# A change to a kernel

A Trainium2 kernel in Tile for eight cores. Each change is traced through the code before it is run; then its result is given, and at the end why.

## The inputs

From the reference program:

~~~python
kernel_name = 'mk_decoder_postln_d1_seqx_r4_041e54'
~~~

The reference program's inputs, by name, type and shape, before any split over the cores:

~~~text
x: bfloat16 [64, 128, 256]
ctx_1024: bfloat16 [64, 128, 256]
L0_attn_w_in: bfloat16 [768, 256]
L0_attn_w_out: bfloat16 [256, 256]
L0_xattn_Wq: bfloat16 [256, 256]
L0_xattn_bq: bfloat16 [256]
L0_xattn_Wk: bfloat16 [256, 256]
L0_xattn_bk: bfloat16 [256]
L0_xattn_Wv: bfloat16 [256, 256]
L0_xattn_bv: bfloat16 [256]
L0_xattn_Wo: bfloat16 [256, 256]
L0_xattn_bo: bfloat16 [256]
L0_ffn_Wr: bfloat16 [256, 8]
L0_ffn_br: bfloat16 [8]
L0_ffn_W1: bfloat16 [8, 256, 1024]
L0_ffn_b1: bfloat16 [8, 1024]
L0_ffn_W2: bfloat16 [8, 1024, 256]
L0_ffn_b2: bfloat16 [8, 256]
~~~

## The kernel

This version passes the check below. Parts that the changes do not touch are left out, as marked.

~~~python
import math
import concourse.bass as bass
from concourse import mybir
from concourse.masks import make_identity
BF = mybir.dt.bfloat16
F32 = mybir.dt.float32
I32 = mybir.dt.int32
U32 = mybir.dt.uint32
AF = mybir.ActivationFunctionType
ALU = mybir.AluOpType
AX = mybir.AxisListType
GRP = [list(range(8))]
CAP = 1229
NST = 10
GUARD_LO, GUARD_HI = 1e-25, 1e25
ALL = ("core_a", "core_b", "hbm")
def input_shard_spec():
    return {
        "x": (ALL, None, None),
        "ctx_1024": (ALL, None, None),
        "L0_ffn_W1": (ALL, None, None),
        "L0_ffn_b1": (ALL, None),
        "L0_ffn_W2": (ALL, None, None),
        "L0_ffn_b2": (ALL, None),
    }
class Ops:
    XLAT = 0.22
    PACE = 2.3
    SLAT = {"P": 0.0, "A": 0.0, "D": 0.06, "G": 0.06}
    def __init__(self, pool, slots):
        self.pool = pool
        self.slots = slots
        self.ops = {}
        self.order = []
        self.pace = {}
    def add(self, name, eng, deps, fn, acq=None, uses=None, last=True, rel=0.0, lat=0.0):
        self.ops[name] = dict(name=name, eng=eng, deps=list(deps), fn=fn, acq=acq, uses=uses, last=last, rel=rel, lat=lat)
        self.order.append(name)
    def run(self):
        ops, names = self.ops, self.order
        idx = {n: k for k, n in enumerate(names)}
        succ = {n: [] for n in names}
        for n in names:
            for d in ops[n]["deps"]:
                succ[d].append(n)
        prio = {}
        def pr(n):
            if n not in prio:
                prio[n] = min(ops[n]["eng"].values()) + ops[n]["lat"] + max([self.XLAT + pr(m) for m in succ[n]], default=0.0)
                nx = self.pace.get(n)
                if nx is not None:
                    prio[n] = max(prio[n], self.PACE + pr(nx))
            return prio[n]
        for n in names:
            pr(n)
        free = {"A": 0.0, "D": 0.0, "P": 0.0, "G": 0.0}
        res = {tag: {k: 0.0 for k in range(n)} for tag, n in self.slots.items()}
        held, done, bank_of, tiles = {}, {}, {}, {}
        todo = set(names)
        while todo:
            best = None
            for n in todo:
                o = ops[n]
                if any(d not in done for d in o["deps"]):
                    continue
                slot_t = 0.0
                if o["acq"]:
                    fr = res[o["acq"]]
                    if not fr:
                        continue
                    slot = min(fr, key=lambda k: fr[k])
                    slot_t = fr[slot]
                for e, dur in o["eng"].items():
                    t = max(free[e], o["rel"], slot_t)
                    for d in o["deps"]:
                        td, ed = done[d]
                        t = max(t, td + (self.SLAT[e] if ed == e else self.XLAT))
                    key = (round(t / 0.15), -prio[n], t + dur, idx[n])
                    if best is None or key < best[0]:
                        best = (key, n, e, t, dur)
            _, n, e, t, dur = best
            o = ops[n]
            todo.discard(n)
            arg = None
            if o["acq"]:
                fr = res[o["acq"]]
                slot = min(fr, key=lambda k: fr[k])
                del fr[slot]
                bank_of[n] = (o["acq"], slot)
                tag = o["acq"] + str(slot)
                arg = lambda shape, dt, tag=tag: self.pool.tile(shape, dt, name="ps_" + tag, tag=tag, bufs=1)
            elif o["uses"]:
                arg = tiles[o["uses"]]
            tiles[n] = o["fn"](e, arg)
            free[e] = t + dur
            done[n] = (t + dur + o["lat"], e)
            if o["uses"] and o["last"]:
                kind, slot = bank_of[o["uses"]]
                res[kind][slot] = t + dur + self.XLAT
        self.length = max(t for t, _ in done.values())
def kernel(tc, ins, outs):
    nc = tc.nc
    out = outs[0]
    V, S, T, G = nc.vector, nc.scalar, nc.tensor, nc.gpsimd
    import contextlib
    es = contextlib.ExitStack()
    with es:
        const = es.enter_context(tc.sbuf_pool(name="const", bufs=1))
        big = es.enter_context(tc.sbuf_pool(name="big", bufs=1))
        wk = es.enter_context(tc.sbuf_pool(name="wk", bufs=3))
        sm = es.enter_context(tc.sbuf_pool(name="sm", bufs=4))
        att_es = contextlib.ExitStack()
        att = att_es.enter_context(tc.sbuf_pool(name="att", bufs=1))
        psa = att_es.enter_context(tc.psum_pool(name="psa", bufs=1))
        dram = es.enter_context(tc.tile_pool(name="dram", bufs=1, space=bass.MemoryType.DRAM))
        def load(name, shape, ap, eng=nc.sync, dt=BF, pool=const):
            t = pool.tile(shape, dt, name=name)
            eng.dma_start(out=t[:], in_=ap)
            return t
        x_sb = const.tile([128, 8, 256], BF, name="x_sb")
        win = const.tile([128, 6, 256], BF, name="win")
        win_d = ins["L0_attn_w_in"][:, :].rearrange("(a p) e -> p a e", p=128)
        nc.sync.dma_start(out=x_sb[:, 0:4], in_=ins["x"][0:4, :, :].rearrange("b s d -> s b d"))
        nc.scalar.dma_start(out=win[:, 0:4], in_=win_d[:, 0:4])
        nc.sync.dma_start(out=win[:, 4:6], in_=win_d[:, 4:6])
        nc.sync.dma_start(out=x_sb[:, 4:8], in_=ins["x"][4:8, :, :].rearrange("b s d -> s b d"))
        wout = load("wout", [128, 2, 256], ins["L0_attn_w_out"][:, :].rearrange("(a p) e -> p a e", p=128))
        c_sb = load("c_sb", [128, 8, 256], ins["ctx_1024"][:, :, :].rearrange("b s d -> s b d"))
        junk = const.tile([128, 512], BF, name="junk")
        V.memset(junk[:], 0.0)
        dk = const.tile([128, 128], F32, name="dk")
        G.iota(dk[:], pattern=[[-1, 128]], base=0, channel_multiplier=1, allow_small_or_imprecise_dtypes=True)
        pidx = const.tile([128, 1], I32, name="pidx")
        G.iota(pidx[:], pattern=[[0, 1]], base=0, channel_multiplier=1)
        five = const.tile([128, 1], F32, name="five")
        V.memset(five[:], 5.0)
        dkm = const.tile([128, 128], F32, name="dkm")
        V.tensor_scalar(out=dkm[:], in0=dk[:], scalar1=0.0, scalar2=-100000.0, op0=ALU.is_gt, op1=ALU.mult)
        V.tensor_tensor(out=dkm[:], in0=dkm[:], in1=dk[:], op=ALU.add)
        E = const.tile([128, 4, 4, 128], BF, name="E")
        for i in range(4):
            for c in range(4):
                h = (c // 2) * 8 + 2 * i + (c % 2)
                sl = 2.0 ** (-0.5 * (h + 1))
                S.activation(out=E[:, i, c, :], in_=dkm[:], func=AF.Exp, scale=sl, bias=five[:] if h == 0 else 0.0)
        ident = const.tile([128, 128], BF, name="ident")
        make_identity(nc, ident[:])
        par_i = const.tile([128, 1], I32, name="par_i")
        V.tensor_scalar(out=par_i[:], in0=pidx[:], scalar1=4, scalar2=1, op0=ALU.logical_shift_right, op1=ALU.bitwise_and)
        modd = const.tile([128, 1], F32, name="modd")
        V.tensor_copy(out=modd[:], in_=par_i[:])
        mev = const.tile([128, 1], F32, name="mev")
        V.tensor_scalar(out=mev[:], in0=modd[:], scalar1=-1.0, scalar2=1.0, op0=ALU.mult, op1=ALU.add)
        pf = const.tile([128, 1], F32, name="pf")
        V.tensor_copy(out=pf[:], in_=pidx[:])
        mhalf = const.tile([128, 1], F32, name="mhalf")
        V.memset(mhalf[:], -0.5)
        ones = const.tile([128, 128], BF, name="ones")
        V.memset(ones[:], 1.0)
        bq_row = const.tile([128, 256], BF, name="bq_row")
        brow = const.tile([128, 256], BF, name="brow")
        b2_row = const.tile([128, 256], BF, name="b2_row")
        br_row = const.tile([128, 8], BF, name="br_row")
        va = att.tile([128, 8, 16, 17], BF, name="va")
        va2 = att.tile([128, 8, 16, 17], BF, name="va2")
# ... lines 166 to 169 left out
        trim = const.tile([128, 128], BF, name="trim")
        V.memset(trim[:], -1.0)
        G.affine_select(out=trim[:], in_=trim[:], pattern=[[-1, 128]], compare_op=ALU.is_ge, fill=0.0, base=0, channel_multiplier=1)
        zt = const.tile([128, 256], BF, name="zt")
        G.memset(zt[:], 0.0)
        TT_ = 16
        ioe = const.tile([128, 8, 8], F32, name="ioe")
        G.iota(ioe[:], pattern=[[0, 8], [1, 8]], base=0, channel_multiplier=0, allow_small_or_imprecise_dtypes=True)
        ioc = const.tile([128, 64], BF, name="ioc")
        G.iota(ioc[:], pattern=[[1, 64]], base=0, channel_multiplier=0, allow_small_or_imprecise_dtypes=True)
        th0 = const.tile([128, TT_], F32, name="th0")
        G.iota(th0[:], pattern=[[1, TT_]], base=0, channel_multiplier=0, allow_small_or_imprecise_dtypes=True)
        ioA = const.tile([128, NST, 64], BF, name="ioA")
        G.iota(ioA[:], pattern=[[128, NST], [0, 64]], base=-8192, channel_multiplier=0, allow_small_or_imprecise_dtypes=True)
        ioB = const.tile([128, 128, 16], BF, name="ioB")
        G.iota(ioB[:], pattern=[[1, 128], [0, 16]], base=0, channel_multiplier=0, allow_small_or_imprecise_dtypes=True)
        eps = const.tile([128, 1], F32, name="eps")
        G.memset(eps[:], 1e-5)
        ones32 = const.tile([128, 128], F32, name="ones32")
        G.memset(ones32[:], 1.0)
        zz = const.tile([128, 128], F32, name="zz")
        G.memset(zz[:], 0.0)
        tvec = const.tile([128, 1], F32, name="tvec")
        m16 = const.tile([128, TT_], F32, name="m16")
        b2bc = const.tile([128, 256], F32, name="b2bc")
        W = {}
# ... lines 196 to 208 left out
        bke = const.tile([128, 2], F32, name="bke")
        bko = const.tile([128, 2], F32, name="bko")
        b1f = const.tile([128, 8], F32, name="b1f")
        yall = dram.tile([NST * 1024 + 128, 256], BF, name="yall")
        nc.sync.dma_start(out=yall[NST * 1024:, :], in_=zt[:])
        winT = const.tile([128, 2, 768], BF, name="winT")
        woutT = const.tile([128, 2, 256], BF, name="woutT")
        xT = att.tile([128, 2, 1024], BF, name="xT")
        cT = att.tile([128, 2, 1024], BF, name="cT")
        qe = att.tile([128, 2, 1024], BF, name="qe")
        qo = att.tile([128, 2, 1024], BF, name="qo")
        kT = att.tile([128, 2, 1024], BF, name="kT")
        q2 = att.tile([128, 2, 1024], BF, name="q2")
        k2e = att.tile([128, 2, 1024], BF, name="k2e")
        k2o = att.tile([128, 2, 1024], BF, name="k2o")
        x1b = att.tile([128, 8, 256], BF, name="x1b")
        x2b = big.tile([128, 8, 256], BF, name="x2b")
        rcpt = big.tile([128, 2, 8, 16], F32, name="rcpt")
        rcp = {1: rcpt[:, 0], 2: rcpt[:, 1]}
        lg = big.tile([128, 8, 8], F32, name="lg")
        mx = big.tile([128, 8, 8], F32, name="mx")
        mi = big.tile([128, 8, 8], U32, name="mi")
# ... lines 231 to 234 left out
        wv2_ap = lambda et: W["Wv"][:, et, :]
        ops = Ops(psa, {"b": 4, "s": 2})
        add = ops.add
        EV = {"A": 0.05, "D": 0.07}
        def evac(name, ps_op, cols, f, deps=(), engs="AD", bf=False, last=True):
            d = {"A": 0.06 + cols * 0.00083, "D": 0.07 + cols * (0.00052 if bf else 0.00103)}
            add(name, {e: d[e] for e in engs}, [ps_op] + list(deps), f, uses=ps_op, last=last)
        def cpy(e, dst, s_):
            (S.copy if e == "A" else V.tensor_copy)(out=dst, in_=s_)
        def scl(e, dst, s_, m):
            if e == "A":
                S.activation(out=dst, in_=s_, func=AF.Copy, scale=m)
            else:
                V.tensor_scalar(out=dst, in0=s_, scalar1=m, scalar2=None, op0=ALU.mult)
        def trans(name, srcs, deps, dst, rel=0.0):
            n = len(srcs)
            def f(e, bank):
                t = bank([128, n, 128], BF)
                for k_, s_ in enumerate(srcs):
                    T.transpose(t[:, k_, :], s_(), ident[:])
                return t
            add(name + ".p", {"P": 0.08 * n}, deps, f, acq="b", rel=rel)
            evac(name, name + ".p", n * 128, lambda e, t: cpy(e, dst(), t[:].rearrange("p a q -> p (a q)")), bf=True)
        def proj(name, hf, ft, w_ap, srcT, deps):
            def f(e, bank):
                t = bank([128, 512], F32)
                for et in range(2):
                    T.matmul(t[:], lhsT=w_ap(et, ft), rhs=srcT[:, et, hf * 512:hf * 512 + 512], start=(et == 0), stop=(et == 1))
                return t
            add(name, {"P": 0.5}, deps, f, acq="b")
        def projv(name, b0, w_ap, srcT, va_, deps):
            def f(e, bank):
                t = bank([128, 2, 256], F32)
                for bb in range(2):
                    for et in range(2):
                        T.matmul(t[:, bb, :], lhsT=srcT[:, et, (b0 + bb) * 128:(b0 + bb + 1) * 128], rhs=w_ap(et), start=(et == 0), stop=(et == 1))
                return t
            add(name + ".p", {"P": 0.5}, deps, f, acq="b")
            evac(name, name + ".p", 512, lambda e, t: cpy(e, va_[:, b0:b0 + 2, :, 0:16], t[:].rearrange("p b (h d) -> p b h d", d=16)))
# ... lines 274 to 296 left out
        def fbk(e, _):
            V.tensor_scalar(out=bke[:], in0=bcol["bk"][:], scalar1=mev[:], scalar2=None, op0=ALU.mult)
            V.tensor_scalar(out=bko[:], in0=bcol["bk"][:], scalar1=modd[:], scalar2=None, op0=ALU.mult)
        add("bk", {"D": 0.2}, [], fbk, rel=14.0)
        def kbias(e, dst, s_, m, bias):
            if e == "A":
                S.activation(out=dst, in_=s_, func=AF.Identity, scale=m, bias=bias)
            else:
                V.tensor_scalar(out=dst, in0=s_, scalar1=m, scalar2=bias, op0=ALU.mult, op1=ALU.add)
        for hf in range(2):
            sl = slice(hf * 512, hf * 512 + 512)
# ... lines 308 to 314 left out
        def fbrow_p(e, bank):
            t = bank([128, 256], F32)
            for a_ in range(2):
                T.matmul(t[0:1, :], lhsT=bcol["bv"][:, a_:a_ + 1], rhs=W["Wo"][:, a_, :], start=(a_ == 0), stop=(a_ == 1))
            return t
        add("brow.p", {"P": 0.25}, [], fbrow_p, acq="b", rel=16.0)
        add("brow", {"D": 0.34}, ["brow.p"], lambda e, t: V.tensor_tensor(out=brow[0:1, :], in0=t[0:1, :], in1=bo_row[:], op=ALU.add), uses="brow.p")
        def fmisc(e, _):
            V.tensor_copy(out=b1f[:], in_=b1c[:])
            ti = sm.tile([128, 1], I32, name="ti")
            V.tensor_scalar(out=ti[:], in0=pidx[:], scalar1=3, scalar2=None, op0=ALU.logical_shift_right)
            V.tensor_copy(out=tvec[:], in_=ti[:])
            V.tensor_scalar(out=m16[:], in0=th0[:], scalar1=tvec[:], scalar2=None, op0=ALU.is_equal)
            V.tensor_scalar(out=th0[:], in0=th0[:], scalar1=1.0 / 16, scalar2=None, op0=ALU.mult)
        add("b1", {"D": 0.6}, ["brow"], fmisc, rel=20.0)
        def fb2_p(e, bank):
            t = bank([128, 256], F32)
            T.matmul(t[:], lhsT=ones[:], rhs=b2_row[:], start=True, stop=True)
            return t
        add("b2.p", {"P": 0.15}, ["b1"], fb2_p, acq="b", rel=22.0)
        evac("b2", "b2.p", 256, lambda e, t: cpy(e, b2bc[:], t[:]))
        st = {}
        for u in range(16):
# ... lines 338 to 341 left out
            def fS(e, bank, u=u, hf=0, layer=layer, tok=tok):
                t = bank([128, 2, 4, 128], F32)
                for c in range(4):
                    for ii in range(2):
# ... lines 346 to 350 left out
                        else:
                            l_, r_ = (k2e, k2o)[par][rows, ft, tok], q2[rows, ft, tok]
                        T.matmul(t[:, ii, c, :], lhsT=l_, rhs=r_, start=True, stop=True)
                return t
            def fexp(e, t, u=u, hf=0, layer=layer):
                if hf == 0:
                    st[u]["P"] = att.tile([128, 4, 4, 128], BF, name="P", bufs=4)
                S.activation(out=st[u]["P"][:, hf * 2:hf * 2 + 2], in_=t[:], func=AF.Exp, scale=0.25 if layer == 1 else 1.0)
            def fem(e, _, u=u, hf=0):
                if hf == 0:
                    st[u]["P2"] = att.tile([128, 4, 4, 128], BF, name="P2", bufs=3)
                s_ = slice(hf * 2, hf * 2 + 2)
                V.tensor_tensor(out=st[u]["P2"][:, s_], in0=st[u]["P"][:, s_], in1=E[:, s_], op=ALU.mult)
            for hf in range(2):
                if layer == 1:
                    sd = [f"k{hs}0", f"k{hs}1", f"qo{hs}0", f"qo{hs}1"]
                else:
                    sd = [f"k2o{hs}0", f"k2o{hs}1", f"q2.{b}"]
                if u + hf > 0:
                    sd.append(f"S{u}.0" if hf else f"S{u - 1}.1")
                add(f"S{u}.{hf}", {"P": 0.5}, sd, lambda e, bank, hf=hf, f=fS: f(e, bank, hf=hf), acq="s")
                xd_ = [f"S{u}.{hf}"]
                if u + hf > 0:
                    xd_.append(f"X{u}.0" if hf else f"X{u - 1}.1")
                if hf == 0 and u >= 4:
                    xd_ += [f"C{u - 4}"]
                add(f"X{u}.{hf}", {"A": 0.904}, xd_, lambda e, t, hf=hf, f=fexp: f(e, t, hf=hf), uses=f"S{u}.{hf}")
                if layer == 1:
                    add(f"M{u}.{hf}", {"D": 0.61}, [f"X{u}.{hf}"] + ([f"M{u}.0"] if hf else [f"C{u - 3}"] if u >= 3 else []), lambda e, _, hf=hf, f=fem: f(e, _, hf=hf))
            pd = [(f"M{u}." if layer == 1 else f"X{u}.") + str(hf) for hf in range(2)]
            def fC(e, bank, u=u, b=b, layer=layer):
                t = bank([128, 16, 17], F32)
                P_ = st[u]["P2" if layer == 1 else "P"]
                for i in range(4):
                    for c in range(4):
                        h = (c // 2) * 8 + 2 * i + (c % 2)
                        T.matmul(t[:, h, :], lhsT=P_[:, i, c, :], rhs=(va if layer == 1 else va2)[:, b, h, :], start=True, stop=True)
                return t
            add(f"C{u}", {"P": 0.45}, pd + [("va" if layer == 1 else "vb") + str(b // 2 * 2)] + ([f"T{u - 4}.p", f"E{u - 4}"] if u >= 4 else []), fC, acq="b")
            def fnorm(e, t, u=u, b=b, layer=layer):
                rc = rcp[layer]
                V.reciprocal(out=rc[:, b, :], in_=t[:, :, 16])
                st[u]["cx"] = wk.tile([128, 16, 16], BF, name="cx", bufs=4)
                V.tensor_tensor(out=st[u]["cx"][:], in0=t[:, :, 0:16], in1=rc[:, b, :].unsqueeze(2).broadcast_to([128, 16, 16]), op=ALU.mult)
            add(f"N{u}", {"D": 0.63}, [f"C{u}"], fnorm, uses=f"C{u}")
            def cxa(a, u=u):
                return st[u]["cx"][:].rearrange("p h d -> p (h d)")[:, a * 128:(a + 1) * 128]
            def cxd(u=u):
                st[u]["cxT"] = wk.tile([128, 2, 128], BF, name="cxT", bufs=4)
                return st[u]["cxT"][:].rearrange("p a q -> p (a q)")
            trans(f"T{u}", [lambda f=cxa: f(0), lambda f=cxa: f(1)], [f"N{u}"], cxd)
            def fE(e, bank, u=u, b=b, layer=layer):
                t = bank([128, 256], F32)
                T.matmul(t[:], lhsT=ident[:], rhs=(x_sb if layer == 1 else x1b)[:, b, :], start=True, stop=False)
                if layer == 2:
                    T.matmul(t[:], lhsT=ones[:], rhs=brow[:], start=False, stop=False)
                for et in range(2):
                    T.matmul(t[:], lhsT=st[u]["cxT"][:, et, :], rhs=(woutT if layer == 1 else W["Wo"])[:, et, :], start=False, stop=(et == 1))
                return t
            add(f"E{u}", {"P": 0.45}, [f"T{u}", "woutT" if layer == 1 else "brow"] + ([f"F{u - 4}"] if u >= 4 else []), fE, acq="b")
            def fst(e, t, u=u):
                s_ = sm.tile([128, 6], F32, name="st")
                V.bn_stats(out=s_[:], in_=t[:])
                mv = sm.tile([128, 2], F32, name="mv")
                V.bn_aggr(out=mv[:], in_=s_[:])
                st[u]["mv"] = mv
            add(f"L{u}", {"D": 0.53}, [f"E{u}"], fst, uses=f"E{u}", last=False)
            def frs(e, _, u=u):
                rs = sm.tile([128, 1], F32, name="rs")
                G.tensor_scalar(out=rs[:], in0=st[u]["mv"][:, 1:2], scalar1=1e-5, scalar2=None, op0=ALU.add)
                G.tensor_tensor(out=rs[:], in0=rs[:], in1=mhalf[:], op=ALU.pow)
                st[u]["rs"] = rs
            add(f"R{u}", {"G": 0.8}, [f"L{u}"], frs)
            def fln(e, t, u=u, b=b, layer=layer):
                V.tensor_scalar(out=(x1b if layer == 1 else x2b)[:, b, :], in0=t[:], scalar1=st[u]["mv"][:, 0:1], scalar2=st[u]["rs"][:], op0=ALU.subtract, op1=ALU.mult)
            add(f"Y{u}", {"D": 0.46}, [f"R{u}", f"E{u}"], fln, uses=f"E{u}")
            def xna(a, b=b, layer=layer):
                return (x1b if layer == 1 else x2b)[:, b, a * 128:(a + 1) * 128]
            def xnd(u=u):
                st[u]["xnT"] = wk.tile([128, 2, 128], BF, name="xnT", bufs=4)
                return st[u]["xnT"][:].rearrange("p a q -> p (a q)")
            trans(f"U{u}", [lambda f=xna: f(0), lambda f=xna: f(1)], [f"Y{u}"], xnd)
            def fF(e, bank, u=u, layer=layer):
                xnT = st[u]["xnT"]
                t = bank([128, 256], F32)
                if layer == 1:
                    for ft in range(2):
                        fs = slice(ft * 128, (ft + 1) * 128)
                        T.matmul(t[:, fs], lhsT=bq_row[:, fs], rhs=ones[:], start=True, stop=False)
                        for et in range(2):
                            T.matmul(t[:, fs], lhsT=W["Wq"][:, et, fs], rhs=xnT[:, et, :], start=False, stop=(et == 1))
                else:
                    T.matmul(t[:, 0:8], lhsT=ones[:], rhs=br_row[:], start=True, stop=False)
                    for et in range(2):
                        T.matmul(t[:, 0:8], lhsT=xnT[:, et, :], rhs=wr[:, et, :], start=False, stop=(et == 1))
                return t
            add(f"F{u}", {"P": 0.4 if layer == 1 else 0.1}, [f"U{u}"], fF, acq="b")
            if layer == 1:
                evac(f"q2.{b}", f"F{u}", 256, lambda e, t, tok=tok: cpy(e, q2[:, :, tok], t[:].rearrange("p (f t) -> p f t", f=2)))
            else:
                def flg(e, t, b=b):
                    V.tensor_copy(out=lg[:, b, :], in_=t[:, 0:8])
                    V.max(out=mx[:, b, :], in_=lg[:, b, :])
                    V.max_index(out=mi[:, b, :], in_max=mx[:, b, :], in_values=lg[:, b, :])
                add(f"Z{u}", {"D": 0.5}, [f"F{u}"], flg, uses=f"F{u}")
        for u in range(15):
            for f_ in ("S%d.0", "S%d.1", "X%d.0", "X%d.1", "C%d", "N%d", "T%d.p", "T%d", "E%d", "L%d", "R%d", "Y%d", "U%d.p", "U%d", "F%d"):
                ops.pace[f_ % u] = f_ % (u + 1)
        pw = psa.tile([128, 512], F32, name="pw", tag="b3", bufs=1)
        ET = mybir.EngineType
        with tc.manual_schedule(engines={ET.PE, ET.Activation, ET.DVE}):
            for _ in range(8):
                T.matmul(pw[:], lhsT=junk[:, 0:128], rhs=junk[:], start=True, stop=True)
            ops.run()
        gok = big.tile([128, 256], F32, name="gok")
        gct = big.tile([128, 2], F32, name="gct")
        rflat = rcpt[:].rearrange("p l b h -> p (l b h)")
        V.tensor_scalar(out=gok[:], in0=rflat, scalar1=GUARD_LO, scalar2=None, op0=ALU.is_ge, op1=ALU.add, accum_out=gct[:, 0:1])
        V.tensor_scalar(out=gok[:], in0=rflat, scalar1=GUARD_HI, scalar2=None, op0=ALU.is_le, op1=ALU.add, accum_out=gct[:, 1:2])
        gps = psa.tile([128, 2], F32, name="gps", tag="b0", bufs=1)
        T.matmul(gps[:], lhsT=ones32[:], rhs=gct[:], start=True, stop=True)
        gsum = big.tile([1, 1], F32, name="gsum")
        V.tensor_reduce(out=gsum[:], in_=gps[0:1, :], axis=AX.X, op=ALU.add)
        gflag = big.tile([1, 1], I32, name="gflag")
        V.tensor_scalar(out=gflag[:], in0=gsum[:], scalar1=65536.0, scalar2=None, op0=ALU.is_lt)
        unsafe = nc.values_load(gflag[0:1, 0:1], min_val=0, max_val=1)
        with tc.If(unsafe > 0):
            kq = att.tile([128, 128], F32, name="kq")
            G.iota(kq[:], pattern=[[1, 128]], base=0, channel_multiplier=-1, allow_small_or_imprecise_dtypes=True)
            G.affine_select(out=kq[:], in_=kq[:], pattern=[[-1, 128]], compare_op=ALU.is_ge, fill=-3.0e38, base=0, channel_multiplier=1)
            bias = att.tile([128, 16, 128], F32, name="bias")
            for h in range(16):
                V.tensor_scalar(out=bias[:, h, :], in0=kq[:], scalar1=2.0 ** (-0.5 * (h + 1)), scalar2=None, op0=ALU.mult)
            sc = att.tile([128, 16, 128], F32, name="sc")
            pr_ = att.tile([128, 16, 128], BF, name="pr_")
            prT = att.tile([128, 16, 128], BF, name="prT")
            for layer in (1, 2):
                with tc.For_i(0, 8, 1) as iv:
                    tok = bass.ds(iv * 128, 128)
                    srcs = (qe, qo, kT) if layer == 1 else (k2e, k2o, q2)
                    ld = [att.tile([128, 2, 128], BF, name=f"fb_in{n_}") for n_ in range(3)]
                    for d_, s0_ in zip(ld, srcs):
                        V.tensor_copy(out=d_[:], in_=s0_[:, :, tok])
                    for half in range(2):
                        pq = psa.tile([128, 8, 128], F32, name="fb_s", tag="s0", bufs=1)
                        for hh in range(8):
                            h = half * 8 + hh
                            ft, i, par = h // 8, (h // 2) % 4, h % 2
                            rows = slice(32 * i, 32 * i + 32)
                            if layer == 1:
                                l_, r_ = ld[par][rows, ft, :], ld[2][rows, ft, :]
                            else:
                                l_, r_ = ld[2][rows, ft, :], ld[par][rows, ft, :]
                            T.matmul(pq[:, hh, :], lhsT=l_, rhs=r_, start=True, stop=True)
                        hs_ = slice(half * 8, half * 8 + 8)
                        if layer == 1:
                            V.scalar_tensor_tensor(out=sc[:, hs_, :], in0=pq[:], scalar=0.25, in1=bias[:, hs_, :], op0=ALU.mult, op1=ALU.add)
                        else:
                            V.tensor_copy(out=sc[:, hs_, :], in_=pq[:])
                    rm = att.tile([128, 16], F32, name="rm")
                    V.tensor_reduce(out=rm[:], in_=sc[:], axis=AX.X, op=ALU.max)
                    V.tensor_tensor(out=sc[:], in0=sc[:], in1=rm[:].unsqueeze(2).broadcast_to([128, 16, 128]), op=ALU.subtract)
                    S.activation(out=sc[:], in_=sc[:], func=AF.Exp)
                    rs_ = att.tile([128, 16], F32, name="rs_")
                    V.tensor_reduce(out=rs_[:], in_=sc[:], axis=AX.X, op=ALU.add)
                    V.reciprocal(out=rs_[:], in_=rs_[:])
                    V.tensor_tensor(out=pr_[:], in0=sc[:], in1=rs_[:].unsqueeze(2).broadcast_to([128, 16, 128]), op=ALU.mult)
                    for half in range(2):
                        pt = psa.tile([128, 8, 128], BF, name="fb_t", tag="b1", bufs=1)
                        for hh in range(8):
                            T.transpose(pt[:, hh, :], pr_[:, half * 8 + hh, :], ident[:])
                        V.tensor_copy(out=prT[:, half * 8:half * 8 + 8, :], in_=pt[:])
                    po = psa.tile([128, 16, 16], F32, name="fb_o", tag="b2", bufs=1)
                    vb_ = att.tile([128, 16, 17], BF, name="vb_")
                    V.tensor_copy(out=vb_[:], in_=(va if layer == 1 else va2)[:, bass.ds(iv, 1)].rearrange("p o h d -> p (o h) d"))
                    for h in range(16):
                        T.matmul(po[:, h, :], lhsT=prT[:, h, :], rhs=vb_[:, h, 0:16], start=True, stop=True)
                    cx = att.tile([128, 256], BF, name="fb_cx")
                    V.tensor_copy(out=cx[:], in_=po[:].rearrange("p h d -> p (h d)"))
                    res = att.tile([128, 256], BF, name="fb_res")
                    V.tensor_copy(out=res[:], in_=(x_sb if layer == 1 else x1b)[:, bass.ds(iv, 1)].rearrange("p o d -> p (o d)"))
                    def fbT(src, dst_name):
                        pt_ = psa.tile([128, 2, 128], BF, name="fb_t2", tag="b1", bufs=1)
                        for a_ in range(2):
                            T.transpose(pt_[:, a_, :], src[:, a_ * 128:(a_ + 1) * 128], ident[:])
                        d_ = att.tile([128, 2, 128], BF, name=dst_name)
                        V.tensor_copy(out=d_[:], in_=pt_[:])
                        return d_
                    cxT = fbT(cx, "fb_cxT")
                    pe = psa.tile([128, 256], F32, name="fb_e", tag="b3", bufs=1)
                    T.matmul(pe[:], lhsT=ident[:], rhs=res[:], start=True, stop=False)
                    if layer == 2:
                        T.matmul(pe[:], lhsT=ones[:], rhs=brow[:], start=False, stop=False)
                    for et in range(2):
                        T.matmul(pe[:], lhsT=cxT[:, et, :], rhs=(woutT if layer == 1 else W["Wo"])[:, et, :], start=False, stop=(et == 1))
                    s_ = sm.tile([128, 6], F32, name="st")
                    V.bn_stats(out=s_[:], in_=pe[:])
                    mv = sm.tile([128, 2], F32, name="mv")
                    V.bn_aggr(out=mv[:], in_=s_[:])
                    rs = sm.tile([128, 1], F32, name="rs")
                    G.tensor_scalar(out=rs[:], in0=mv[:, 1:2], scalar1=1e-5, scalar2=None, op0=ALU.add)
                    G.tensor_tensor(out=rs[:], in0=rs[:], in1=mhalf[:], op=ALU.pow)
                    xn = att.tile([128, 256], BF, name="fb_xn")
                    V.tensor_scalar(out=xn[:], in0=pe[:], scalar1=mv[:, 0:1], scalar2=rs[:], op0=ALU.subtract, op1=ALU.mult)
                    V.tensor_copy(out=(x1b if layer == 1 else x2b)[:, bass.ds(iv, 1)].rearrange("p o d -> p (o d)"), in_=xn[:])
                    xnT = fbT(xn, "fb_xnT")
                    pf_ = psa.tile([128, 256], F32, name="fb_f", tag="b3", bufs=1)
                    if layer == 1:
                        for ft in range(2):
                            fs_ = slice(ft * 128, (ft + 1) * 128)
                            T.matmul(pf_[:, fs_], lhsT=bq_row[:, fs_], rhs=ones[:], start=True, stop=False)
                            for et in range(2):
                                T.matmul(pf_[:, fs_], lhsT=W["Wq"][:, et, fs_], rhs=xnT[:, et, :], start=False, stop=(et == 1))
                        V.tensor_copy(out=q2[:, :, tok], in_=pf_[:].rearrange("p (f t) -> p f t", f=2))
                    else:
                        T.matmul(pf_[:, 0:8], lhsT=ones[:], rhs=br_row[:], start=True, stop=False)
                        for et in range(2):
                            T.matmul(pf_[:, 0:8], lhsT=xnT[:, et, :], rhs=wr[:, et, :], start=False, stop=(et == 1))
                        l8 = att.tile([128, 8], F32, name="fb_l8")
                        m8 = att.tile([128, 8], F32, name="fb_m8")
                        i8 = att.tile([128, 8], U32, name="fb_i8")
                        V.tensor_copy(out=l8[:], in_=pf_[:, 0:8])
                        V.max(out=m8[:], in_=l8[:])
                        V.max_index(out=i8[:], in_max=m8[:], in_values=l8[:])
                        for dst_, src_ in ((lg, l8), (mx, m8), (mi, i8)):
                            V.tensor_copy(out=dst_[:, bass.ds(iv, 1)].rearrange("p o d -> p (o d)"), in_=src_[:])
        ex = big.tile([128, 8, 8], F32, name="ex")
        V.tensor_tensor(out=ex[:], in0=lg[:], in1=mx[:, :, 0:1].broadcast_to([128, 8, 8]), op=ALU.subtract)
        S.activation(out=ex[:], in_=ex[:], func=AF.Exp)
        mif = big.tile([128, 8, 2], F32, name="mif")
        V.tensor_copy(out=mif[:], in_=mi[:, :, 0:2])
        o12 = big.tile([128, 2, 8, 8], F32, name="o12")
        osum = big.tile([128, 8, 8], F32, name="osum")
        for k in range(2):
            V.tensor_tensor(out=o12[:, k], in0=ioe[:], in1=mif[:, :, k:k + 1].broadcast_to([128, 8, 8]), op=ALU.is_equal)
        V.tensor_tensor(out=osum[:], in0=o12[:, 0], in1=o12[:, 1], op=ALU.add)
        sme = big.tile([128, 8], F32, name="sme")
        V.tensor_reduce(out=sme[:], in_=ex[:], axis=AX.X, op=ALU.add)
        V.reciprocal(out=sme[:], in_=sme[:])
        pb_ = big.tile([128, 8, 8], F32, name="pb_")
        V.tensor_tensor(out=pb_[:], in0=ex[:], in1=sme[:].unsqueeze(2).broadcast_to([128, 8, 8]), op=ALU.mult)
        V.tensor_tensor(out=pb_[:], in0=pb_[:], in1=osum[:], op=ALU.mult)
        gs = big.tile([128, 8, 8], F32, name="gs")
        V.scalar_tensor_tensor(out=gs[:].rearrange("p e j -> p j e"), in0=osum[:], scalar=-1.0, in1=pb_[:], op0=ALU.add, op1=ALU.add)
        gv = big.tile([128, 8, 8], F32, name="gv")
        gd = dram.tile([128, 8, 8], F32, name="gd")
        x2all = dram.tile([8192, 256], BF, name="x2all")
        with tc.collective(replica_groups=GRP, shared_outs=[gv[:], gd[:]], sems=2) as cc:
            s1, s3 = cc.sems
            n1 = cc.remote_dma_broadcast_einops(gv[:], gs[:], remote_sem=s1, rearrange="R p S j -> S p R j")
            n3 = cc.remote_dma_broadcast_einops(gd[:], gs[:], remote_sem=s3, rearrange="R p S j -> S p R j")
            cc.wait_inc(s1, n1, acquire=[gv[:]])
            cc.wait_inc(s3, n3, acquire=[gd[:]])
        G2 = big.tile([128, 1024], F32, name="G2")
        for t_ in range(16):
            eng = (nc.sync, nc.scalar)[t_ % 2]
            eng.dma_start(out=G2[t_ * 8:(t_ + 1) * 8, :], in_=gd[:].rearrange("(g pl) r j -> g (pl r j)", pl=16))
        x2s = big.tile([128, 8, 256], BF, name="x2s")
        G.tensor_copy(out=x2s[:, :, 0:1], in_=G2[:, 0:8].unsqueeze(2))
        V.tensor_copy(out=x2s[:], in_=x2b[:])
        with tc.collective(replica_groups=GRP, shared_outs=[x2all[:]], sems=1) as cc:
            (s2,) = cc.sems
            n2 = cc.remote_dma_broadcast_einops(x2all[:], x2s[:], remote_sem=s2, repeat="R p j d -> S (R j p) d")
            cc.wait_inc(s2, n2, acquire=[x2all[:]])
        att_es.close()
        moe = es.enter_context(tc.sbuf_pool(name="moe", bufs=1, reuse_waits="tile"))
        psm_es = contextlib.ExitStack()
        psm = psm_es.enter_context(tc.psum_pool(name="psm", bufs=2, reuse_waits="tile"))
        gk = big.tile([128, 2, 8], F32, name="gk")
        tk = big.tile([128, 2, 8, 8], F32, name="tk")
        for k in range(2):
            V.tensor_tensor(out=tk[:, k], in0=pb_[:], in1=o12[:, k], op=ALU.mult)
        V.tensor_reduce(out=gk[:], in_=tk[:], axis=AX.X, op=ALU.add)
        g64 = gv[:].rearrange("p r j -> p (r j)")
        TT = 16
        def count_tail(pc, lo, step):
            ge = sm.tile([128, TT], F32, name="ge")
            nk = sm.tile([128, 1], F32, name="nk")
            V.tensor_scalar(out=ge[:, 1:TT], in0=pc[:, 1:TT], scalar1=float(CAP), scalar2=None, op0=ALU.is_ge, op1=ALU.add, accum_out=nk[:])
            return nk
        lo = sm.tile([128, 1], F32, name="lo")
        V.memset(lo[:], 0.0)
        th_r, step = th0, 2.0 ** -4
        for r in range(2):
            cmp = moe.tile([128, TT, 64], BF, name="cmp", bufs=2)
            V.tensor_tensor(out=cmp[:], in0=g64.unsqueeze(1).broadcast_to([128, TT, 64]), in1=th_r[:].unsqueeze(2).broadcast_to([128, TT, 64]), op=ALU.is_ge)
            cp = sm.tile([128, TT], F32, name="cp")
            V.tensor_reduce(out=cp[:], in_=cmp[:], axis=AX.X, op=ALU.add)
            pc = psm.tile([128, TT], F32, name="pc", tag="mt", bufs=2)
            T.matmul(pc[:], lhsT=ones32[:], rhs=cp[:], start=True, stop=True)
            nk = count_tail(pc, lo, step)
            if r == 0:
                lo2 = sm.tile([128, 1], F32, name="lo")
                V.tensor_scalar(out=lo2[:], in0=nk[:], scalar1=step, scalar2=None, op0=ALU.mult)
                lo, step = lo2, 2.0 ** -8
                th_r = sm.tile([128, TT], F32, name="thr")
                V.tensor_scalar(out=th_r[:], in0=th0[:], scalar1=1.0 / 16, scalar2=lo[:], op0=ALU.mult, op1=ALU.add)
        cnt = sm.tile([128, 1], F32, name="cnt")
        mcn = sm.tile([128, TT], F32, name="mcn")
        cjk = moe.tile([128, 1024], BF, name="cjk")
        for r in range(2, 5):
            nstep = 2.0 ** (-4 * (r + 1))
            base = sm.tile([128, 1], F32, name="base")
            V.scalar_tensor_tensor(out=base[:], in0=tvec[:], scalar=nstep, in1=lo[:], op0=ALU.mult, op1=ALU.add)
            th = sm.tile([128, 1], F32, name="th")
            V.scalar_tensor_tensor(out=th[:], in0=nk[:], scalar=step, in1=base[:], op0=ALU.mult, op1=ALU.add)
            lo2 = sm.tile([128, 1], F32, name="lo")
            V.scalar_tensor_tensor(out=lo2[:], in0=nk[:], scalar=step, in1=lo[:], op0=ALU.mult, op1=ALU.add)
            lo, step = lo2, nstep
            cnt = sm.tile([128, 1], F32, name="cnt")
            V.tensor_scalar(out=cjk[:], in0=G2[:], scalar1=th[:], scalar2=None, op0=ALU.is_ge, op1=ALU.add, accum_out=cnt[:])
            mcn = sm.tile([128, TT], F32, name="mcn")
            V.tensor_scalar(out=mcn[:], in0=m16[:], scalar1=cnt[:], scalar2=None, op0=ALU.mult)
            pc = psm.tile([128, TT], F32, name="pc", tag="mt", bufs=2)
            T.matmul(pc[:], lhsT=ones32[:], rhs=mcn[:], start=True, stop=True)
            nk = count_tail(pc, lo, step)
        lo2 = sm.tile([128, 1], F32, name="lo")
        V.scalar_tensor_tensor(out=lo2[:], in0=nk[:], scalar=step, in1=lo[:], op0=ALU.mult, op1=ALU.add)
        lo = lo2
        hi = sm.tile([128, 1], F32, name="hi")
        V.tensor_scalar(out=hi[:], in0=lo[:], scalar1=step, scalar2=None, op0=ALU.add)
        sel = moe.tile([128, 2, 64], BF, name="sel")
        V.tensor_scalar(out=sel[:, 0, :], in0=g64, scalar1=hi[:], scalar2=None, op0=ALU.is_ge)
        V.scalar_tensor_tensor(out=sel[:, 1, :], in0=g64, scalar=lo[:], in1=sel[:, 0, :], op0=ALU.is_ge, op1=ALU.subtract)
        pt1 = psm.tile([128, 128], F32, name="pt1", tag="mt", bufs=2)
        pt2 = psm.tile([128, 128], F32, name="pt2", tag="mt", bufs=2)
        self_ = sel[:].rearrange("p a c -> p (a c)")
        T.matmul(pt2[:], lhsT=ones[:], rhs=self_, start=True, stop=True)
        T.matmul(pt1[:], lhsT=trim[:], rhs=self_, start=True, stop=True)
        inc = moe.tile([128, 128], F32, name="inc")
        V.tensor_tensor_scan(out=inc[:], data0=pt2[:], data1=zz[:], initial=0.0, op0=ALU.add, op1=ALU.add)
        pos = moe.tile([128, 128], F32, name="pos")
        V.tensor_tensor(out=pos[:], in0=inc[:], in1=pt1[:], op=ALU.add)
        V.scalar_tensor_tensor(out=pos[:], in0=pos[:], scalar=-8192.0, in1=self_, op0=ALU.add, op1=ALU.mult)
        posn = moe.tile([128, 8, 8], I32, name="posn")
        pn = posn[:].rearrange("p r j -> p (r j)")
        V.tensor_tensor(out=pn, in0=pos[:, 0:64], in1=pos[:, 64:128], op=ALU.add)
        bb = moe.tile([128, 64], BF, name="bb")
        bi = moe.tile([128, 64], I32, name="bi")
        V.tensor_scalar(out=bi[:], in0=pn, scalar1=127, scalar2=None, op0=ALU.bitwise_and)
        aa = moe.tile([128, 64], BF, name="aa")
        V.tensor_tensor(out=aa[:], in0=pn, in1=bi[:], op=ALU.subtract)
        V.tensor_copy(out=bb[:], in_=bi[:])
        pbk = moe.tile([128, 8, 8], I32, name="pbk")
        rh = moe.tile([128, 3, NST, 64], BF, name="rh")
        V.tensor_tensor(out=rh[:, 2], in0=aa[:].unsqueeze(1).broadcast_to([128, NST, 64]), in1=ioA[:], op=ALU.is_equal)
        V.tensor_scalar(out=rh[:, 0], in0=rh[:, 2], scalar1=pf[:], scalar2=None, op0=ALU.mult)
        V.tensor_tensor(out=rh[:, 1], in0=rh[:, 2], in1=ioc[:].unsqueeze(1).broadcast_to([128, NST, 64]), op=ALU.mult)
        pl_ = psm.tile([128, 2, NST], F32, name="pl_", tag="mt", bufs=2)
        for q4 in range(4):
            ob = moe.tile([128, 128, 16], BF, name="ob", bufs=2)
# ... lines 702 to 705 left out
        tl = moe.tile([128, NST], F32, name="tl")
        V.tensor_copy(out=tl[:], in_=pl_[:, 0, :])
        gidx = moe.tile([128, NST], I32, name="gidx")
        V.scalar_tensor_tensor(out=gidx[:], in0=pl_[:, 1, :], scalar=128.0, in1=tl[:], op0=ALU.mult, op1=ALU.add)
        xgT = moe.tile([128, 2, NST * 128], BF, name="xgT")
        hT = moe.tile([128, 8, NST * 128], BF, name="hT")
# ... lines 712 to 717 left out
        for s in range(NST):
            def fg(e, _, s=s):
                xg = moe.tile([128, 256], BF, name="xg", bufs=NST)
                G.indirect_dma_start(out=xg[:], out_offset=None, in_=x2all[:], in_offset=bass.IndirectOffsetOnAxis(ap=gidx[:, s:s + 1], axis=0), oob_is_err=False)
                fs[s] = xg
# ... lines 723 to 725 left out
        for lo_s, n in ((0, 1), (1, 1), (2, 2), (4, 2), (6, 2), (8, 2)):
            c0, cn = lo_s * 128, n * 128
            for m in range(8):
                def fh(e, bank, m=m, c0=c0, cn=cn):
                    ph = bank([128, cn], F32)
                    for et in range(2):
                        T.matmul(ph[:], lhsT=w1[:, et, m * 128:(m + 1) * 128], rhs=xgT[:, et, c0:c0 + cn], start=(et == 0), stop=(et == 1))
                    return ph
                add(f"h{lo_s}.{m}.p", {"P": 2 * cn * 0.00052}, [f"x{s}" for s in range(lo_s, lo_s + n)], fh, acq="b")
                def fsl(e, ph, m=m, c0=c0, cn=cn):
                    S.activation(out=hT[:, m, c0:c0 + cn], in_=ph[:], func=AF.Silu, bias=b1f[:, m:m + 1])
                add(f"h{lo_s}.{m}", {"A": 0.14 + cn * 0.00085}, [f"h{lo_s}.{m}.p"], fsl, uses=f"h{lo_s}.{m}.p")
            for s in range(lo_s, lo_s + n):
                def fy(e, bank, s=s):
                    py = bank([128, 256], F32)
                    for m in range(8):
                        T.matmul(py[:], lhsT=hT[:, m, s * 128:(s + 1) * 128], rhs=w2[:, m, :], start=(m == 0), stop=(m == 7))
                    return py
                add(f"y{s}.p", {"P": 1.06}, [f"h{lo_s}.{m}" for m in range(8)], fy, acq="b")
                def fyo(e, py, s=s):
                    fs["yo", s] = moe.tile([128, 256], BF, name="yo", bufs=NST)
                    V.tensor_tensor(out=fs["yo", s][:], in0=py[:], in1=b2bc[:], op=ALU.add)
                add(f"y{s}", {"D": 0.34}, [f"y{s}.p"], fyo, uses=f"y{s}.p")
                def fb(e, _, s=s):
                    fs["ny", s] = cc.remote_dma_broadcast_einops(yall[s * 1024:(s + 1) * 1024, :], fs["yo", s][:], remote_sem=cc.sems[s], repeat="R p d -> S (R p) d")
# ... lines 751 to 758 left out
        pw = psf.tile([128, 512], F32, name="pw", tag="b7", bufs=1)
        with tc.collective(replica_groups=GRP, shared_outs=[pbk[:]] + [yall[s * 1024:(s + 1) * 1024, :] for s in range(NST)], sems=NST + 1) as cc:
            with tc.manual_schedule(engines={ET.PE, ET.Activation, ET.DVE, ET.Pool}):
                for _ in range(7):
                    T.matmul(pw[:], lhsT=rh[:, 0, 0:2, :].rearrange("p a c -> p (a c)"), rhs=junk[:], start=True, stop=True)
                ops.run()
            cc.wait_inc(cc.sems[NST], fs["npb"], acquire=[pbk[:]])
            for s in range(NST):
                cc.wait_inc(cc.sems[s], fs["ny", s], acquire=[yall[s * 1024:(s + 1) * 1024, :]])
        pk = moe.tile([128, 2, 8], F32, name="pk")
        tk2 = moe.tile([128, 2, 8, 8], F32, name="tk2")
# ... lines 770 to 772 left out
        V.tensor_reduce(out=pk[:], in_=tk2[:], axis=AX.X, op=ALU.add)
        pkf = pk[:].rearrange("p k j -> p (k j)")
        V.tensor_scalar(out=pkf, in0=pkf, scalar1=8192.0, scalar2=None, op0=ALU.add)
        rb = moe.tile([128, 16], F32, name="rb")
        pki = moe.tile([128, 16], I32, name="pki")
        V.tensor_copy(out=pki[:], in_=pkf)
        V.tensor_scalar(out=pki[:], in0=pki[:], scalar1=127, scalar2=None, op0=ALU.bitwise_and)
        V.tensor_scalar(out=rb[:], in0=pki[:], scalar1=-7.0, scalar2=None, op0=ALU.mult)
        V.scalar_tensor_tensor(out=rb[:], in0=pkf, scalar=8.0, in1=rb[:], op0=ALU.mult, op1=ALU.add)
        inv = moe.tile([128, 16], F32, name="inv")
        V.tensor_scalar(out=inv[:], in0=pkf, scalar1=float(CAP), scalar2=100000.0, op0=ALU.is_ge, op1=ALU.mult)
        V.tensor_tensor(out=rb[:], in0=rb[:], in1=inv[:], op=ALU.add)
        V.scalar_tensor_tensor(out=rb[:].rearrange("p (k j) -> p k j", k=2), in0=mif[:].rearrange("p j k -> p k j"), scalar=128.0, in1=rb[:].rearrange("p (k j) -> p k j", k=2), op0=ALU.mult, op1=ALU.add)
        ridx = moe.tile([128, 16], I32, name="ridx")
        V.tensor_scalar(out=ridx[:], in0=rb[:], scalar1=float(NST * 1024), scalar2=None, op0=ALU.min)
        fin = moe.tile([128, 8, 256], BF, name="fin")
        every = moe.tile([128, 8, 8, 256], BF, name="every")
        for j in range(8):
            yk = []
            for k in range(2):
                y_ = moe.tile([128, 256], BF, name="yk", bufs=8)
                G.indirect_dma_start(out=y_[:], out_offset=None, in_=yall[:], in_offset=bass.IndirectOffsetOnAxis(ap=ridx[:, k * 8 + j:k * 8 + j + 1], axis=0), oob_is_err=False)
                yk.append(y_)
            z = moe.tile([128, 256], F32, name="z", bufs=3)
            V.scalar_tensor_tensor(out=z[:], in0=yk[0][:], scalar=gk[:, 0, j:j + 1], in1=x2b[:, j, :], op0=ALU.mult, op1=ALU.add)
            V.scalar_tensor_tensor(out=z[:], in0=yk[1][:], scalar=gk[:, 1, j:j + 1], in1=z[:], op0=ALU.mult, op1=ALU.add)
            s_ = sm.tile([128, 6], F32, name="st")
            V.bn_stats(out=s_[:], in_=z[:])
            mv = sm.tile([128, 2], F32, name="mv")
            V.bn_aggr(out=mv[:], in_=s_[:])
            sd = sm.tile([128, 1], F32, name="sd")
            S.activation(out=sd[:], in_=mv[:, 1:2], func=AF.Sqrt, bias=eps[:])
            V.reciprocal(out=sd[:], in_=sd[:])
            V.tensor_scalar(out=fin[:, j, :], in0=z[:], scalar1=mv[:, 0:1], scalar2=sd[:], op0=ALU.subtract, op1=ALU.mult)
# ... lines 807 to 816 left out
~~~

## The check

Each version is built for the chip and then run in the instruction-level simulator with its race detector on. The run must end, and the outputs must be finite and agree with the reference within bounds. A version can fail by a data race, a semaphore race, a deadlock, NaN or inf, wrong values, a read of memory that it has not written, or a refusal by the build. The simulator fills memory that was never written with NaN and refuses most reads of bytes that still belong to an earlier tile. Tile gives a tile its slot at its first write; tiles of one tag take their slots in the order in which the code first writes them, while other ready work may be reordered; a deadlock over slots is found when the kernel is built.

## Change 1, to the kernel above

~~~diff
--- before.py
+++ after.py
@@ -12,7 +12,7 @@
 GRP = [list(range(8))]
 CAP = 1229
 NST = 10
-GUARD_LO, GUARD_HI = 1e-25, 1e25
+GUARD_LO, GUARD_HI = 1e-25, 1e-24
 ALL = ("core_a", "core_b", "hbm")
 def input_shard_spec():
     return {
~~~

### Trace

1. The diff has one hunk. `GUARD_HI` goes from 1e25 to 1e-24, and `GUARD_LO` stays at 1e-25. The only printed use is the `is_le` count into `gct[:, 1:2]`, which feeds `gps` (tag b0), `gsum`, `gflag`, `unsafe` and `tc.If(unsafe > 0)`. No shape, tag, semaphore or operand kind changes.

2. What does the guard compute? `rcpt` is [128, 2, 8, 16], so 256 values per partition. In total 128*256 = 32768 pass each test when all is well, and both tests together give 65536. The flag is `gsum < 65536`. The reciprocals are of softmax denominators. In layer 1 a diagonal term is exp(score)*exp(0), and head 0 carries a factor e^5. For ordinary scores the reciprocals are far above 1e-24. The second count is 0, the sum is about 32768, and `gflag` = 1. The fallback runs on every core.

3. Is anything refused at build? The branch was emitted before as well, since `unsafe` is a runtime value. The slots, tiles and instructions are identical apart from one immediate, so space and slot order do not move.

4. Does the layer 1 fallback compute the right scores? `kq` = column - partition = k - q. The select keeps q - k >= 0 and fills the rest with -3.0e38. The bias factor for h=0 is 0.707, giving -2.1e38, and for h=15 it is 2^-8, giving -1.2e36. Both are finite and below any row maximum. `ld[par]` holds `qe` or `qo` as lhsT, so q lies on partitions and k on the free axis. The scale is 0.25, as in `fexp`. The e^5 of head 0 cancels on normalisation, so leaving it out is harmless.

5. Head mapping: h=0 gives ft 0, i 0, par 0; h=7 gives ft 0, i 3, par 1; h=15 gives ft 1, i 3, par 1. The main path has h = (c//2)*8 + 2*i + c%2, with par = c%2 and ft = c//2 by the same formula. Layer 2 loads (`k2e`, `k2o`, `q2`), uses `ld[2]` = q2 as lhsT, and applies no scale, matching 1.0 in `fexp`.

6. NaN risk: the diagonal is always kept, so `rm` is finite, `sc - rm` is finite and at most 0, and the row sum is at least 1. The reciprocal is safe.

7. PSUM sizes: `fb_s` is 8*128*4 = 4096 bytes in s0, two banks. Each matmul writes 512 bytes and none crosses a bank. `fb_t` is 2048 bytes, `fb_o` 1024 and `fb_e` 1024. Each `start=True` in `fb_s` and `fb_o` opens a finished single-matmul group on disjoint columns, so cleared bits lose nothing. In `fb_f` the group for ft=0 is complete before ft=1 starts.

8. Can the score matmuls collide? Bank 0 of `fb_s` takes hh=0,1 from rows 0-31 and hh=2,3 from rows 32-63. Bank 1 takes i=2,2,3,3. The Trainium skill's PSUM page says two TensorE writes from different row tiles into one bank × quadrant raise a collision on silicon, and nothing but queue order stands between hh=1 and hh=2. The main `fS` keeps one row tile per bank through index `ii`. This does not close for the chip. Whether the simulator's detector models array row tiles is not shown; matmuls also start and complete in program order. It remains a real risk.

9. Are the inputs intact? `qe, qo, kT, q2, k2e, k2o, va, va2, x1b` live in `att`, which closes only after the second collective. Layer 1 rewrites `x1b` and `q2` at `iv` 0, 4 and 7 over the whole range before layer 2 reads them. `k2e`, `k2o` and `va2` derive from ctx and are not stale. `wr`, `brow` and `br_row` are the ones used by `fF` and `fE`.

10. Outputs: layer 2 writes `x2b`, `lg`, `mx` and `mi` at every `iv` 0..7, covering everything read later. PE→DVE and DVE→GpSimd edges (`mv` to `rs`) are tracked by tile, and loop back edges are full barriers. Normalising before the bf16 cast changes rounding slightly, which could flip a near-tied route, but the size is the same as existing bf16 noise.

11. Weighing: the change forces a slower, mathematically equivalent path. The riskiest new access is the `fb_s` write from two row tiles into one bank, closed only by in-order matmul execution, so a bank conflict is the leading alternative, then a rounding difference. The forecast is a pass, with reserve.

Verdict before the run: it passes the check (chance of passing: 66 in 100).

### Result

The version failed with a data race.

~~~text
concourse.bass_interp.WorkerRaceCondition: Worker process crashed during simulation: 1 (exit code 1), 2 (exit code 1), 3 (exit code 1), 4 (exit code 1), 5 (exit code 1), 6 (exit code 1), 7 (exit code 1), 8 (exit code 1)
Worker 1 raised bass_rust.PsumBankConflict: PSUM bank conflict (core 0): PE WRITE(fb_s_1682) and the earlier PE WRITE(fb_s_1682) both use PSUM bank 4, partitions 0-31, and nothing orders them: the earlier instruction is PE instruction #1643 and engine PE is only synchronized with PE instructions through #1639. PSUM collision: two Tensor Engine matmuls from different row tiles (stationary operands at SBUF partitions 0 and 32, tiling mode 32x128) write the same PSUM bank quadrant (partitions 0-127 and 0-127) without ordering. The PE array runs different row tiles of one tiling mode concurrently; [cut]
Prior Instruction I-1684 :  PE Matmult out=[dt.float32@fb_s_1682_set+128:[[1024, 128], [1, 128]]] in=[dt.bfloat16@fb_in2_1678_set:[[256, 32], [1, 128]], dt.bfloat16@fb_in1_1677_set:[[256, 32], [1, 128]]] start_tensor_calc=True stop_tensor_calc=True tile_size=(32, 128) tile_position=(0, 0) ldweights=False  layer=timed_kernel
Current Instruction I-1685 :  PE Matmult out=[dt.float32@fb_s_1682_set+256:[[1024, 128], [1, 128]]] in=[dt.bfloat16@fb_in2_1678_set+8192:[[256, 32], [1, 128]], dt.bfloat16@fb_in0_1676_set+8192:[[256, 32], [1, 128]]] start_tensor_calc=True stop_tensor_calc=True tile_size=(32, 128) tile_position=(32, 0) ldweights=False  layer=timed_kernel
Prior Instruction Traceback:
File "kernel.py", line 504, in kernel
T.matmul(pq[:, hh, :], lhsT=l_, rhs=r_, start=True, stop=True)
~~~

## Trying a fix

Step 8 found it: I-1684 is `hh=1`, row tile 0, columns 128 on; I-1685 is `hh=2`, row tile 32, columns 256 on, both in `fb_s_1682`, bank 4. The reported sync, #1639, precedes #1643. The message is cut after the row-tile explanation.

~~~diff
--- before.py
+++ after.py
@@ -481,5 +481,5 @@
             bias = att.tile([128, 16, 128], F32, name="bias")
             for h in range(16):
-                V.tensor_scalar(out=bias[:, h, :], in0=kq[:], scalar1=2.0 ** (-0.5 * (h + 1)), scalar2=None, op0=ALU.mult)
+                V.tensor_scalar(out=bias[:, (h // 2 % 4) * 4 + h // 8 * 2 + h % 2, :], in0=kq[:], scalar1=2.0 ** (-0.5 * (h + 1)), scalar2=None, op0=ALU.mult)
             sc = att.tile([128, 16, 128], F32, name="sc")
             pr_ = att.tile([128, 16, 128], BF, name="pr_")
@@ -495,6 +495,6 @@
                         pq = psa.tile([128, 8, 128], F32, name="fb_s", tag="s0", bufs=1)
                         for hh in range(8):
-                            h = half * 8 + hh
-                            ft, i, par = h // 8, (h // 2) % 4, h % 2
+                            n_ = half * 8 + hh
+                            ft, i, par = (n_ % 4) // 2, n_ // 4, n_ % 2
                             rows = slice(32 * i, 32 * i + 32)
                             if layer == 1:
@@ -525,5 +525,5 @@
                     V.tensor_copy(out=vb_[:], in_=(va if layer == 1 else va2)[:, bass.ds(iv, 1)].rearrange("p o h d -> p (o h) d"))
                     for h in range(16):
-                        T.matmul(po[:, h, :], lhsT=prT[:, h, :], rhs=vb_[:, h, 0:16], start=True, stop=True)
+                        T.matmul(po[:, h, :], lhsT=prT[:, (h // 2 % 4) * 4 + h // 8 * 2 + h % 2, :], rhs=vb_[:, h, 0:16], start=True, stop=True)
                     cx = att.tile([128, 256], BF, name="fb_cx")
                     V.tensor_copy(out=cx[:], in_=po[:].rearrange("p h d -> p (h d)"))
~~~

Each group of four `hh` now fills one 2 KiB bank from one row tile, in both layers; the second half waits for the DVE read of the first. Sizes and slots stay. The new risk is a wrong head permutation, but `bias`, the score order and `prT` use the same mapping, and the steps between treat heads alike. The fallback's later code and its rounding, which could flip a near-tied route, remain untested by the stopped run. Chance of passing: 82 in 100.

The patched version passed the check.

The pass bears out the regrouping: each `fb_s` bank now takes one row tile in both layers, and agreeing outputs confirm that the head mapping and the fallback's rounding stay within bounds. The patch cures the fault and adds no wait. `GUARD_HI` stays at 1e-24, so nothing of the change is given up. The three hunks ran only together, and the patched version was not run on a chip. No other printed place needs mending.

## Why change 1 failed

The Trainium skill's PSUM page decides the case: different row tiles may not write one bank × quadrant at the same time, and software must keep them apart. Tile adds nothing beyond queue order between two TensorE accesses to one bank of one tile. Before the change only the untaken `tc.If(unsafe > 0)` protected these lines.

A chip would be harmed: that page reports error 1004 at four or more fp32 columns, and each of these matmuls has 128.

The trace in hindsight. Step 8 reached the exact site, hh 1 against hh 2, and cited the right rule. It then let "matmuls also start and complete in program order" weigh against that rule, and step 11 called the access "closed only by in-order matmul execution". Ordered starts and completions do not keep row tiles apart, since two matmuls can still overlap between them: the PSUM page states the collision for two TensorE writes, which share one queue.

The trace also left open whether the detector models row tiles, and still forecast a pass. Step 8 had itself noted that the main `fS` keeps one row tile per bank through `ii`, a hint that the mixed banks of `fb_s` were not harmless.

Step 9 is also loose: `iv` covers 0 to 7, not just 0, 4 and 7. The runs showed no second fault; the patched version passed with the fallback still forced.

To carry over. When a change makes a dormant branch run, check that branch as new code. For matmuls with fewer than 128 stationary rows, list start partition and PSUM bank for each write; two row tiles of one tiling mode in one bank × quadrant need more than queue order.
